# A change to a kernel

A Trainium2 kernel in Tile. Each change is traced through the code before it is run; then its result is given, and at the end why.

## The inputs

The reference program's inputs, by name, type and shape:

~~~text
x: float32 [32, 128, 128]
cond_1024: float32 [32, 128]
L0_cond_Wx: float32 [128, 512]
L0_cond_Wh: float32 [128, 512]
L0_cond_b: float32 [512]
L0_ffn_norm_weight: float32 [128]
L0_ffn_router_w: float32 [8, 128]
L0_ffn_sw1: float32 [128, 512]
L0_ffn_sb1: float32 [512]
L0_ffn_sw2: float32 [512, 128]
L0_ffn_sb2: float32 [128]
L0_ffn_ew1: float32 [8, 128, 512]
L0_ffn_eb1: float32 [8, 512]
L0_ffn_ew2: float32 [8, 512, 128]
L0_ffn_eb2: float32 [8, 128]
~~~

## The kernel

This version passes the check below. Parts that the changes do not touch are left out, as marked.

~~~python
from contextlib import ExitStack
from bisect import bisect_right
import numpy as np
import concourse.bacc as bacc
import concourse.bass as bass
import concourse.tile as _tile
from concourse import mybir
from concourse._compat import with_exitstack
from concourse.bass_utils import run_bass_kernel_spmd
from concourse.masks import make_identity, make_upper_triangular
F32 = mybir.dt.float32
F16 = mybir.dt.float16
I32 = mybir.dt.int32
AF = mybir.ActivationFunctionType
ALU = mybir.AluOpType
AX = mybir.AxisListType
N, T, D, H, E = 32, 128, 128, 512, 8
TPT = 4
NT = T // TPT
WS = 64.0
IWS = 1.0 / WS
FS = 16.0
IYS = 1.0 / (FS * FS)
W1, W2, B2, B1, WF = 1024, 0, 2048, 2176, 2184
RL = 2184
HOP = {
    ("DVE", "DVE"): 128, ("DVE", "ACT"): 130, ("ACT", "DVE"): 148, ("ACT", "ACT"): 130,
    ("DVE", "PE"): 150, ("ACT", "PE"): 160, ("PE", "ACT"): 198, ("PE", "DVE"): 198,
    ("DVE", "POOL"): 155, ("POOL", "DVE"): 80, ("ACT", "POOL"): 160, ("POOL", "ACT"): 80,
    ("POOL", "POOL"): 100, ("PE", "PE"): 0,
}
VERBOSE = False
WGAP, WFRAC = 250, 0.5
NL1, NYO, NZ = 2, 1, 3
TAIL, TL1 = (0, 1, 2), 2
PLAN = (("s", 8), ("s", 9), ("s", 8), ("s", 6), ("d", 1))
# ... lines 37 to 43 stand in the diff
NW = 5
NXB = 4
FINE = 1
class Op:
    __slots__ = ("eng", "start", "end", "fn", "lat", "seq")
class Sched:
    def __init__(self):
        self.busy = {}
        self.ops = []
    def _slot(self, eng, t, cost):
        iv = self.busy.setdefault(eng, [])
        k = max(bisect_right(iv, (t, 0)) - 1, 0)
        while k < len(iv):
            s, e = iv[k]
            if t + cost <= s:
                return t
            t = max(t, e)
            k += 1
        return t
    def hold(self, res, t0, t1):
        iv = self.busy.setdefault(res, [])
        iv.insert(bisect_right(iv, (t0, t1)), (t0, t1))
    @staticmethod
    def ready(eng, deps, war=(), after=0):
        r = after
        for d in deps:
            r = max(r, d.end + d.lat + HOP.get((d.eng, eng), 60))
        for d in war:
            r = max(r, d.end + d.lat + (0 if d.eng == eng else HOP.get((d.eng, eng), 60)))
        return r
    def op(self, eng, cost, fn, deps=(), war=(), lat=0, after=0, also=()):
        return self.any([(eng, cost, fn)], deps, war, lat, after, also)
    def any(self, alts, deps=(), war=(), lat=0, after=0, also=()):
        best = None
        for eng, cost, fn in alts:
            t = self.ready(eng, deps, war, after)
            while True:
                t1 = self._slot(eng, t, cost)
                for r in also:
                    t1 = self._slot(r, t1, cost)
# ... lines 84 to 86 left out
            if best is None or t + cost < best[0]:
                best = (t + cost, t, eng, cost, fn)
        _, t, eng, cost, fn = best
        o = Op()
        o.eng, o.start, o.end, o.fn, o.lat, o.seq = eng, t, t + cost, fn, lat, len(self.ops)
        self.hold(eng, t, t + cost)
        for r in also:
            self.hold(r, t, t + cost)
        self.ops.append(o)
        return o
    def dma(self, fn, nbytes, deps=(), war=(), sp=475, hw=450, n=1, rate=360, after=0):
        o = self.op("SP", sp * n, fn, deps, war, after=after)
        x = int(nbytes / rate)
        t = self._slot("DE", o.end - sp + hw + 650, x)
        self.hold("DE", t, t + x)
        o.lat = t + x + 900 - o.end
        return o
    def emit(self):
        for o in sorted(self.ops, key=lambda o: (o.start, o.seq)):
            o.fn()
@with_exitstack
def kernel_body(ctx, tc, x, cond, wx, wh, lb, nw, rw, sw1, sb1, sw2, sb2, ew1, eb1, ew2, eb2, out):
    nc = tc.nc
    S = Sched()
    for e in ("PE", "ACT", "DVE", "POOL", "SP"):
        S.hold(e, 0, 560)
    cp = ctx.enter_context(tc.tile_pool(name="cp", bufs=1))
    pp = ctx.enter_context(tc.tile_pool(name="pp", bufs=1, space=bass.MemoryType.PSUM))
    def sb(shape, dt, name):
        return cp.tile(shape, dt, name=name)
    def ring(n, shape, dt, name):
        return [cp.tile(shape, dt, name=f"{name}{i}") for i in range(n)]
    ident = sb([128, 128], F32, "ident")
    ident16 = sb([128, 128], F16, "ident16")
    ones16 = sb([128, 128], F16, "ones16")
# ... lines 122 to 125 left out
    lraw = ring(2, [128, 512], F32, "lraw")
    lbraw = sb([4, 128], F32, "lbraw")
    lsel = sb([36, 4], F32, "lsel")
    selx = sb([36, TPT, 3, N], F16, "selx")
    sely = sb([36, 128], F16, "sely")
# ... lines 131 to 136 left out
    RC = RL + (1024 if FULL else 0)
    recf = sb([128, E + 1, RC // 2], F32, "rec")
    rec = recf.bitcast(F16)
# ... lines 140 to 145 left out
    live = {}
    def tl(name, i, shape, dt, bufs=4):
# ... lines 148 to 159 left out
    def hl(t): return hl2(t // TPT)[:, t % TPT, :]
# ... lines 161 to 163 left out
    XB = [b.rearrange("p a b -> p (a b)")[:, 0:TPT * 3 * N].rearrange("p (s g n) -> p s g n", s=TPT, g=3) for b in XBF]
    YB = YBF.rearrange("p a (b n) -> p (a b) n", n=N)
# ... lines 166 to 206 left out
    def split(dsth, dstl, src, dep, war=(), n=512, scale=WS):
        c2 = int(69 + 0.52 * n)
        o1 = S.any([
            ("DVE", c2, lambda: nc.vector.tensor_scalar(dsth, src, scale, None, ALU.mult)),
            ("ACT", int(93 + 0.83 * n), lambda: nc.scalar.activation(dsth, src, AF.Copy, scale=scale)),
        ], [dep])
        o2 = S.op("DVE", int(69 + 1.03 * n),
                  lambda: nc.vector.scalar_tensor_tensor(dstl, src, scale, dsth, ALU.mult, ALU.subtract), [dep, o1])
        return [o1, o2]
# ... lines 216 to 220 left out
            hi.append(S.op(*(("DVE", 202, lambda s_=s_: nc.vector.tensor_scalar(dst[:, 0, s_], src[:, s_], WS, None, ALU.mult)) if alts == "D" else
                             ("ACT", 307, lambda s_=s_: nc.scalar.activation(dst[:, 0, s_], src[:, s_], AF.Copy, scale=WS))), [o]))
        for h, (d, s_) in zip(hi, ((0, slice(0, 256)), (1, slice(256, 512)))):
            lo.append(S.op("DVE", 335, lambda s_=s_: nc.vector.scalar_tensor_tensor(dst[:, 1, s_], src[:, s_], WS, dst[:, 0, s_], ALU.mult, ALU.subtract), [h]))
# ... lines 225 to 230 left out
    o_x0t = S.op("PE", 110 * CD, lambda: nc.tensor.transpose(P0, xall[:, 0, :], ident), [o_x[0], o_id])
    o_x0h = S.op("ACT", 160, lambda: nc.scalar.activation(xTl(0)[:, 0, 0, :], P0, AF.Copy), [o_x0t])
    o_x0l = S.op("DVE", 202, lambda: nc.vector.tensor_tensor(xTl(0)[:, 0, 1, :], P0, xTl(0)[:, 0, 0, :], ALU.subtract), [o_x0h])
    H0 = YO[0][:, 0:N]
    o_h0t = S.op("PE", 60 * CD, lambda: nc.tensor.transpose(H0, craw, ident[0:N, 0:N]), [o_c, o_id])
# ... lines 236 to 238 left out
        o_h0h = S.op("DVE", 102, lambda: nc.vector.tensor_copy(hh(-1), H0), [o_h0t])
        o_h0l = S.op("DVE", 102, lambda: nc.vector.tensor_tensor(hl(-1), H0, hh(-1), ALU.subtract), [o_h0h])
        o_lbh = S.op("DVE", 135, lambda: nc.vector.tensor_scalar(lb16[0:4, :], lbraw, WS, None, ALU.mult), [o_lb, o_init])
        o_lbs = S.op("DVE", 202, lambda: nc.vector.scalar_tensor_tensor(lb16[32:36, :], lbraw, WS, lb16[0:4, :], ALU.mult, ALU.subtract), [o_lbh])
# ... lines 243 to 246 left out
    zuse = {}
# ... lines 248 to 254 left out
    def xgroup(g):
        use = sum((o_xuse.get(j, []) for j in range(4 * g - 8, 4 * g - 4)), [])
        r_, x_ = xr(g), xTl(g)
        parts = [(1, 2), (2, 4)] if g == 0 else [(0, 2), (2, 4)]
        los = []
# ... lines 260 to 264 left out
            hi = S.any([("DVE", 68 + 67 * n, lambda a=a, b=b, src=src: nc.vector.tensor_copy(r_[:, a:b, 0, :], src)),
                        ("ACT", 95 + 106 * n, lambda a=a, b=b, src=src: nc.scalar.activation(r_[:, a:b, 0, :], src, AF.Copy))],
                       [o_x[4 * g + a]], o_xd.get(g - 2, []))
            lo = S.op("DVE", 69 + 133 * n, lambda a=a, b=b, src=src: nc.vector.tensor_tensor(r_[:, a:b, 1, :], src, r_[:, a:b, 0, :], ALU.subtract),
                      [hi], o_xd.get(g - 2, []))
# ... lines 270 to 281 left out
    def prefetch(j):
        xt = xTl(j // 4)[:, j % 4]
        X, Y = XB[j % 2], YB[:, (j % 4) * 4:(j % 4) * 4 + 4, :]
        pdeps = o_xt[j] + [o_lbs, o_sel] + o_wxs
        wy = [o_tanhg[j - 1]] if j % 4 == 0 and j else [o_pre[j - 1][-1]] if j else []
        def part(g, s0, s1):
# ... lines 288 to 294 left out
        by = lambda: nc.tensor.matmul(Y, lhsT=lb16, rhs=sely, start=j % 4 == 0, stop=False, skip_group_check=True)
# ... lines 296 to 300 left out
        else:
            mms.append(S.op("PE", 164, bx, pdeps, war))
            for g in range(3):
                mms.append(S.op("PE", 168, part(g, 0, 4), pdeps, war + mms))
            mms.append(S.op("PE", 224, lambda: (by(), part(3, 0, 4)()), pdeps, wy, also=("Y",)))
        o_xuse[j] = mms
        o_pre[j] = mms
    def prefetch_rest():
        xt = xTl(0)[:, 0]
        for g in range(4):
            def fn(g=g):
                for a, b in X3:
                    nc.tensor.matmul(YB[:, 1:4, :] if g == 3 else XB[0][:, 1:4, g, :], lhsT=wxl[:, a, g * 128:g * 128 + 128],
                                     rhs=xt[:, b, N:128], start=False, stop=False, skip_group_check=True)
            o_pre[0].append(S.op("PE", 250, fn, o_pre[0], o_sig[0] + [o_tanhg[0]], also=("Y",) if g == 3 else ()))
    made = {}
    def mk(name, t, inst, *old):
        inst = inst.ins
        made.setdefault((name, t), []).append(inst)
        for n, k in old:
            for i in made.get((n, k), ()):
                tc.declare_no_dep(inst, i, reason="ordered through the recurrence")
    def mm(o, l, r, stop):
        return nc.tensor.matmul(o, lhsT=l, rhs=r, start=False, stop=stop, skip_group_check=True)
# ... lines 325 to 329 left out
    def lstm_step(j, s):
# ... lines 331 to 337 left out
        def lo_fn(gs):
            def fn():
                for g in gs:
                    cs = slice(g * 128, g * 128 + 128)
                    mk('p1', t, mm(dst(j, s, g), whl[:, 0, cs], hl(t - 1), True))
            return fn
        p0 = S.op("PE", 205, hi_fn, [hh_d] + o_whs, o_pre[j])
        p1 = S.op("PE", 27, lo_fn((3,)), [hl_d, p0])
        p2 = S.op("PE", 81, lo_fn((0, 1, 2)), [hl_d, p1])
        a0 = S.op("ACT", 78, lambda: mk('a0', t, nc.scalar.activation(gt(t)[:, 2, :], dst(j, s, 3), AF.Tanh, scale=IWS), ('a0', t - 4)), [p1], war_gt.get(t - 2, []))
        a1 = S.op("ACT", 105, lambda: mk('a1', t, nc.scalar.activation(gt(t)[:, 0:2, :], XB[j % 2][:, s, 0:2, :], AF.Sigmoid, scale=IWS), ('a1', t - 4)), [p2], war_gt.get(t - 2, []))
        a2 = S.op("ACT", 78, lambda: mk('a2', t, nc.scalar.activation(gt(t)[:, 4, :], XB[j % 2][:, s, 2, :], AF.Sigmoid, scale=IWS), ('a2', t - 4)), [p2], war_gt.get(t - 2, []))
        d0 = S.op("DVE", 135, lambda: nc.vector.tensor_tensor(prod(t), gt(t)[:, 0:2, :], gt(t)[:, 2:4, :], ALU.mult), [a0, a1, c_prev])
        d1 = S.op("DVE", 102, lambda: nc.vector.tensor_tensor(gt(t + 1)[:, 3, :], prod(t)[:, 0, :], prod(t)[:, 1, :], ALU.add), [d0])
        a3 = S.op("ACT", 120, lambda: mk('a3', t, nc.scalar.activation(tnh(t), gt(t + 1)[:, 3, :], AF.Tanh), ('a3', t - 4)), [d1])
        d2 = S.op("DVE", 102, lambda: mk('d2', t, nc.vector.tensor_tensor(hh(t), gt(t)[:, 4, :], tnh(t), ALU.mult), *[('p0', t - 15 + i) for i in range(2)]), [a3, a2], [])
        d3 = S.op("DVE", 102, lambda: nc.vector.tensor_tensor(h32(t), gt(t)[:, 4, :], tnh(t), ALU.mult), [a3, a2])
        d4 = S.op("DVE", 102, lambda: mk('d4', t, nc.vector.tensor_tensor(hl(t), h32(t), hh(t), ALU.subtract), *[('p1', t - 15 + i) for i in range(2)]), [d2, d3], [])
        war_gt[t] = [d0, d3, a3]
        o_tanhg[j] = a0
        S.hold("Y", p1.start - 30, a0.end + 170)
        o_sig.setdefault(j, []).extend([a1, a2])
        c_prev, hh_d, hl_d = d1, d2, d4
        o_hs.setdefault(j, []).append(d4)
    o_xt[0] = [o_x0h, o_x0l]
    prefetch(0)
    for j in range(NT):
# ... lines 365 to 371 left out
        elif j % 8 == 4:
# ... lines 373 to 376 left out
            prefetch(j + 1)
    lstm_end = o_hs[NT - 1][-1].end
    for i, b in enumerate(TAIL):
        bank = XBF[b] if b < 2 else YBF
        (L1F if i < TL1 else YOF).append(bank if i < TL1 else bank[:, 0, :])
        (p_use if i < TL1 else y_use)[(len(L1F) if i < TL1 else len(YOF)) - 1] = {"zr": o_sig[NT - 1] + o_sig[NT - 2] + [o_tanhg[NT - 1]]}
    first = o_wxs + o_whs
    rwu = {-2: first, -1: first}
    def rec_w(e, which, k):
        src = (sw1 if e == E else ew1[e]) if which == 0 else (sw2 if e == E else ew2[e])
        stg = wraw[k % 4]
        if which == 0:
            o = ld(stg, src, 262144, (), rwu.get(k - 4, []))
            b = W1
# ... lines 391 to 397 stand in the diff
                                      ("ACT", 518, lambda: nc.scalar.activation(f, stg, AF.Copy, scale=FS))], [o])]
        return rwu[k]
    o_nw = dma(lambda: nc.sync.dma_start(nwb, nw[None, :].to_broadcast([128, D])), 65536)
    o_rr = ld(rraw, rw, 4096)
    o_b1 = dma(lambda: (nc.sync.dma_start(b1raw[0:E, :], eb1), nc.sync.dma_start(b1raw[E:E + 1, :], sb1[None, :])), 20000, n=2)
    def b2_fn():
        nc.sync.dma_start(b2raw[0:E, :], eb2)
        nc.sync.dma_start(b2raw[E:E + 1, :], sb2[None, :])
    o_b2 = dma(b2_fn, 9000, n=2)
    o_i16 = S.op("ACT", 200, lambda: nc.scalar.activation(ident16, ident, AF.Copy), [o_id])
    o_rwT = S.op("PE", 60, lambda: nc.tensor.transpose(M1[:, 0:E], rraw, ident[0:E, 0:E]), [o_rr, o_id])
    o_rwc = S.op("DVE", 80, lambda: nc.vector.tensor_copy(rwf, M1[:, 0:E]), [o_rwT])
    o_rws = split(rwt[:, 0, :], rwt[:, 1, :], rwf, o_rwc, n=8)
    o_zb2 = S.op("POOL", 1000, lambda: nc.gpsimd.memset(rec[:, :, B2:B1], 0.0))
# ... lines 412 to 414 left out
    o_b1t = S.op("PE", 240, b1t_fn, [o_b1, o_id])
    o_b1c = S.op("DVE", 120, lambda: nc.vector.tensor_scalar(
        rec[:, :, B1:WF].bitcast(F32), M1[:, 128:192].rearrange("p (c e) -> p e c", c=4)[:, 0:E + 1, :], FS, None, ALU.mult), [o_b1t])
    o_b2h = split(b2hl[:, 0, :], b2hl[:, 1, :], b2raw, o_b2, n=128, scale=FS * FS)
    def b2m_fn():
        for r in range(2):
            nc.sync.dma_start(rec[32 * r:32 * r + 1, :, B2:B1], b2hl[:, r, :])
# ... lines 422 to 424 left out
    for e in [E] + list(range(E)):
        o_rec[e] = rec_w(e, 0, kk) + rec_w(e, 1, kk + 1) + [o_b1c, o_b2s]
        kk += 2
    st = ring(4, [128, 8], F32, "st")
    n32 = ring(2, [128, D], F32, "n32")
    row = sb([128, NT, 2, D], F16, "row")
    xT = sb([128, NT, 2, 128], F16, "xT")
    prob = ring(3, [128, KB, E], F32, "prob")
    tk = ring(2, [128, 5, KB, E], F32, "tk")
    tv = ring(2, [128, 6, KB], F32, "tv")
    m12 = ring(2, [128, KB, E], F16, "m12")
    zr = ring(NZ, [128, 4, 128], F32, "zr")
    zh = ring(NZ, [128, 4, 128], F16, "zh")
# ... lines 438 to 470 stand in the diff
    def consts_fn():
# ... lines 472 to 481 stand in the diff
        zs = []
        for b0 in range(0, NB_[c], LG):
            n = min(LG, NB_[c] - b0)
            zs.append(dma(lambda b0=b0, n=n: nc.sync.dma_start(
                XS[c][b0 * 128:(b0 + n) * 128, :].rearrange("(p k) d -> p (k d)", p=128), zero[:, 0:n * 256]), n * 65536, [o_k], after=when))
        return zs
    tp_war, tr_war, rt_war, rk_war = [o_b1c], [o_b1c], [], []
    n32_war = {}
    o_tp = {}
    def tstage(j):
        nonlocal tp_war
        s_ = st[j % 4]
        r_, n_ = row[:, j], n32[j % 2]
        def tp_fn():
            for k, h in enumerate((hh2(j), hl2(j))):
                nc.tensor.matmul(M1[:, 0:128], lhsT=h.rearrange("p t n -> p (t n)"), rhs=ident16, start=(k == 0), stop=(k == 1))
        tp = S.op("PE", 112, tp_fn, o_hs[j] + [o_i16], tp_war)
        o_tp[j] = tp
        sq = S.op("ACT", 251, lambda: nc.scalar.activation(junk, M1[:, 0:128], AF.Square, accum_out=s_[:, 0:1]), [tp])
        def rs_fn():
            g = nc.gpsimd
            g.tensor_scalar(s_[:, 1:2], s_[:, 0:1], 1.0 / D, 1e-8, ALU.mult, ALU.add)
            g.tensor_tensor(s_[:, 2:3], s_[:, 1:2], mhalf, ALU.pow)
            g.tensor_tensor(s_[:, 3:4], s_[:, 2:3], s_[:, 2:3], ALU.mult)
            g.tensor_tensor(s_[:, 4:5], s_[:, 3:4], s_[:, 1:2], ALU.mult)
            g.tensor_scalar(s_[:, 5:6], s_[:, 4:5], -0.5, 1.5, ALU.mult, ALU.add)
            g.tensor_tensor(s_[:, 6:7], s_[:, 2:3], s_[:, 5:6], ALU.mult)
        rs = S.op("POOL", 1300, rs_fn, [sq, o_id])
        nm = S.op("DVE", 263, lambda: nc.vector.scalar_tensor_tensor(n_, M1[:, 0:128], s_[:, 6:7], nwb, ALU.mult, ALU.mult), [rs, tp, o_nw], n32_war.get(j - 2, []))
        tp_war = [sq, nm]
        hi = S.any([("DVE", 135, lambda: nc.vector.tensor_copy(r_[:, 0, :], n_)),
                    ("ACT", 200, lambda: nc.scalar.activation(r_[:, 0, :], n_, AF.Copy))], [nm])
        lo = S.op("DVE", 202, lambda: nc.vector.tensor_tensor(r_[:, 1, :], n_, r_[:, 0, :], ALU.subtract), [hi])
        n32_war[j] = [hi, lo]
        return [hi, lo]
    def router(js, rows, pr, row_users, dt):
        nonlocal tr_war, rt_war
        j0, kb = js[0], len(js)
        evs = {}
        if dt:
            o = dma(lambda: nc.sync.dma_start_transpose(out=xT[:, j0:j0 + kb].rearrange("p j h d -> p (j h) d"),
                                                        in_=row[:, j0:j0 + kb].rearrange("p j h d -> p (j h d)")),
                    65536 * kb, sum((rows[j] for j in js), []), sp=1244, hw=625, rate=292)
            evs = {j: o for j in js}
        else:
            for j in js:
# ... lines 528 to 530 left out
                tr = S.op("PE", 112, tr_fn, rows[j] + [o_i16], tr_war)
                evs[j] = S.any([("ACT", 265, lambda j=j: nc.scalar.activation(xT[:, j].rearrange("p h d -> p (h d)"), MTR, AF.Copy)),
                                ("DVE", 200, lambda j=j: nc.vector.tensor_copy(xT[:, j].rearrange("p h d -> p (h d)"), MTR))], [tr])
                tr_war = [evs[j]]
        RT = M1[:, 256:256 + kb * E]
        def rt_fn():
            for i, j in enumerate(js):
                for k, (a, b) in enumerate(((0, 0), (0, 1), (1, 0))):
                    nc.tensor.matmul(RT[:, i * E:i * E + E], lhsT=xT[:, j, a, :], rhs=rwt[:, b, :],
                                     start=(k == 0 and i == 0), stop=(k == 2), skip_group_check=True)
        rt = S.op("PE", 76 * kb, rt_fn, list(evs.values()) + o_rws, rt_war)
        sg = S.op("ACT", 52 + 7 * kb, lambda: nc.scalar.activation(pr.rearrange("p k e -> p (k e)"), RT, AF.Sigmoid, scale=IWS), [rt], row_users)
        rt_war = [sg]
        return evs, sg
    nbatch = [0]
    bwar = {}
    def batch(tiles, i0, sgs, ch, c, dense):
        nonlocal rk_war
        ib = nbatch[0]
        nbatch[0] += 1
# ... lines 551 to 557 stand in the diff
        cost = 69 + n
        def bc(a):
            return a.unsqueeze(2).to_broadcast([128, kb, E])
        revb = rev.unsqueeze(1).to_broadcast([128, kb, E])
        last = list(sgs) + [o_id]
        pw = bwar.get(ib - 2, [])
        def d(fn, c=cost):
            nonlocal last
            o = S.op("DVE", c, fn, last, pw)
            last = [o]
            return o
        d(lambda: v.tensor_reduce(V[:, 0, :], P, AX.X, ALU.max))
        d(lambda: v.tensor_tensor(K[:, 0], P, bc(V[:, 0, :]), ALU.is_equal))
        d(lambda: v.tensor_tensor(K[:, 1], K[:, 0], revb, ALU.mult))
        d(lambda: v.tensor_reduce(V[:, 1, :], K[:, 1], AX.X, ALU.max))
        d(lambda: v.tensor_tensor(M[:, 0], revb, bc(V[:, 1, :]), ALU.is_equal))
        oP = d(lambda: v.scalar_tensor_tensor(K[:, 2], M[:, 0], -2.0, P, ALU.mult, ALU.add))
        d(lambda: v.tensor_reduce(V[:, 2, :], K[:, 2], AX.X, ALU.max))
        d(lambda: v.tensor_tensor(K[:, 3], K[:, 2], bc(V[:, 2, :]), ALU.is_equal))
        d(lambda: v.tensor_tensor(K[:, 4], K[:, 3], revb, ALU.mult))
        d(lambda: v.tensor_reduce(V[:, 3, :], K[:, 4], AX.X, ALU.max))
        oM = d(lambda: v.tensor_tensor(M[:, 1], revb, bc(V[:, 3, :]), ALU.is_equal))
        res = {"P": [oP]}
        use = [oM]
        if not dense:
            omh = d(lambda: v.tensor_tensor(Mh, M[:, 0], M[:, 1], ALU.add))
            RK = M1[:, 384:384 + n]
            CT = M1[:, 384 + n:384 + n + E]
            def rk_fn():
                nc.tensor.matmul(RK, lhsT=tri, rhs=Mh.rearrange("p k e -> p (k e)"), start=True, stop=False, skip_group_check=True)
                for i in range(kb):
                    if i + 1 < kb:
                        nc.tensor.matmul(RK[:, (i + 1) * E:], lhsT=ones16, rhs=Mh[:, i:i + 1, :].to_broadcast([128, kb - 1 - i, E]),
# ... lines 591 to 607 stand in the diff
        d(lambda: v.tensor_tensor(w_all[:, j0:j0 + kb, 0], V[:, 0, :], V[:, 5, :], ALU.mult), 75)
        ow = d(lambda: v.tensor_tensor(w_all[:, j0:j0 + kb, 1], V[:, 2, :], V[:, 5, :], ALU.mult), 75)
        res["w"] = ow
        if dense:
            cb = comb[ib % 2]
            sc = w_all[:, j0, :]
            d(lambda: v.tensor_scalar(K[:, 3, 0, :], M[:, 1, 0, :], sc[:, 1:2], IYS, ALU.mult, ALU.mult))
            d(lambda: v.tensor_scalar(K[:, 4, 0, :], M[:, 0, 0, :], sc[:, 0:1], IYS, ALU.mult, ALU.mult))
            ow = S.op("DVE", cost, lambda: v.tensor_tensor(cb, K[:, 4, 0, :], K[:, 3, 0, :], ALU.add), last, comb_use.get(ib - 2, []))
            comb_use[ib] = []
# ... lines 618 to 631 stand in the diff
        late = front > lstm_end
        ip, P = pick(L1F if late else L1, p_use)
        iy, y = pick(YOF if late else YO, y_use)
        pu, py = p_use.get(ip, {}), y_use.get(iy, {})
        l1, zo = [], []
        b1v = rc[:, b1:b1 + 8].bitcast(F32)
        TRI = ((0, 0), (0, 1), (1, 0))
        for c in range(4):
            def l1_fn(c, ks):
                for k in ks:
                    a, b = TRI[k]
                    nc.tensor.matmul(P[:, c, :], lhsT=rc[:, a * 512 + c * 128 + w1:a * 512 + c * 128 + w1 + 128], rhs=xt[:, b, :],
                                     start=(k == 0 and c == 0), stop=(k == 2), skip_group_check=True)
            for ks in ((0,), (1,), (2,)) if FINE else ((0, 1, 2),):
                l1.append(S.op("PE", 56 * len(ks), lambda c=c, ks=ks: l1_fn(c, ks), list(xdeps) + list(rdeps), pu.get("zr", []) + l1[-1:]))
        for c in range(4):
            zo.append(S.any([("ACT", 251, lambda c=c: nc.scalar.activation(zr_[:, c, :], P[:, c, :], AF.Relu, bias=b1v[:, c:c + 1])),
# ... lines 649 to 655 stand in the diff
                       zo[2 * q:2 * q + 2], pz.get("l2", []))
            lo = S.op("DVE", 335, lambda sl=sl: nc.vector.tensor_tensor(zl_[:, sl, :], zr_[:, sl, :], zh_[:, sl, :], ALU.subtract), [hi], pz.get("l2", []))
# ... lines 658 to 686 stand in the diff
            l1, _, e = unit(xT[:, j], [ev], rec[:, E, :], o_rec[E],
                            [("DVE", 200, lambda y: nc.vector.scalar_tensor_tensor(xall[:, j, :], y, IYS, xall[:, j, :], ALU.mult, ALU.add))],
                            ([o_x[j]], o_xuse0[j]))
            base_op[j] = e
            return l1
        return go
    def dense(j, ev, e, res):
        def go():
            cb = res["comb"]
            l1, _, o = unit(xT[:, j], [ev], rec[:, e, :], o_rec[e],
                            [("DVE", 263, lambda y: nc.vector.scalar_tensor_tensor(xall[:, j, :], y, cb[:, e:e + 1], xall[:, j, :], ALU.mult, ALU.add))],
                            ([base_op[j], res["w"]], []))
            base_op[j] = o
            comb_use[res['ib']].append(o)
            if e == E - 1:
                store(j, o)
            return l1
        return go
# ... lines 705 to 746 stand in the diff
    def blocks(c, ch):
        B = NB_[c]
        thunks = []
        for b0 in range(0, B, LG):
# ... lines 751 to 757 stand in the diff
        def go():
            if q == 0:
                g = gr["g"] = gidx[0]
                gidx[0] += 1
                xt_ = xbT[g % NXB]
                gr["x"] = dma(lambda: nc.sync.dma_start_transpose(out=xt_[:, :, 0:n * 128], in_=XS[c][b0 * 128:(b0 + n) * 128, :]),
# ... lines 764 to 770 stand in the diff
                i = bcount[0]
                bcount[0] += 1
# ... lines 773 to 782 stand in the diff
            if b >= E:
                buse[i] = l2[-1:]
            gr["ev"].append(e)
            gr["l1"] += l1[-1:]
            if q == n - 1:
                guse_x[g] = gr["l1"]
                os_ = dma(lambda: nc.sync.dma_start(YS[c][b0 * 128:(b0 + n) * 128, :].rearrange("(k p) d -> p k d", p=128), y_[:, 0:n, :]),
                          65536 * n, gr["ev"])
                yuse[g] = [os_]
                ch["ys"].append(os_)
            return l1
        return go
    gcount = [0]
    guse = {}
    def combine(c, j, ch):
        i = gcount[0]
        gcount[0] += 1
        g_ = gg[i % 4]
        gs = []
        for a in range(2):
            gs.append(S.op("POOL", 1040, lambda a=a: nc.gpsimd.indirect_dma_start(
                out=g_[:, a, :], out_offset=None, in_=YS[c][:, :],
                in_offset=bass.IndirectOffsetOnAxis(ap=slot_all[:, j, a:a + 1], axis=0)), ch["ys"] + [ch["pos"]], guse.get(i - 4, []), lat=1750))
        c1 = S.op("DVE", 263, lambda: nc.vector.scalar_tensor_tensor(xall[:, j, :], g_[:, 0, :], w_all[:, j, 0:1], xall[:, j, :], ALU.mult, ALU.add), [gs[0], ch["w"][j], base_op[j]])
# ... lines 807 to 816 stand in the diff
    tiles = []
    for c, (mode, k) in enumerate(PLAN):
        j0 = sum(q for _, q in PLAN[:c])
        tiles += [(j0 + i, c, i, mode, k) for i in range(k)]
    chunks = {}
    cur = []
# ... lines 823 to 829 stand in the diff
        ch = chunks[c]
        ch["rows"][j] = tstage(j)
        cur.append(j)
        if mode == "s" and len(cur) < KB and i < k - 1:
            return
        js, kb = cur, len(cur)
        cur = []
# ... lines 837 to 854 stand in the diff
                        out=XS[c][:, :], out_offset=bass.IndirectOffsetOnAxis(ap=slot_all[:, jj, a:a + 1], axis=0),
                        in_=row[:, jj].rearrange("p h d -> p (h d)"), in_offset=None).ins
# ... lines 857 to 873 stand in the diff
    nxt = 0
    while nxt < NT or queue:
        if nxt < NT:
            due = o_hs[max(nxt - LOOK, 0)][-1].end
            if not queue or front >= due or min(q[0] for q in queue) >= due:
                route(*tiles[nxt])
                nxt += 1
                continue
        place_next()
        combine_ready()
    combine_ready()
    WARM = pp.tile([128, 96], F32, name="WARM")
    def wmm(n):
        for _ in range(n):
            nc.tensor.matmul(WARM, lhsT=ones16, rhs=ones16[:, 0:96], start=True, stop=True, skip_group_check=True)
    pe = list(S.busy["PE"])
    end = o_hs[NT - 1][-1].end
    HAM = 3413
    lim = 2 * HAM
    t = o_init.end + 170
    for a, b in pe:
        for cold in (1, 0):
            g0, g1 = (t, min(a, lim)) if cold else (max(t, lim), a)
            if cold and g1 - g0 > 120:
                n = int((g1 - g0 - 40) / 80)
                S.op("PE", 80 * n, lambda n=n: wmm(n), [o_init], after=g0)
            if not cold and g1 < end and g1 - g0 > WGAP:
                n = int(WFRAC * (g1 - g0) / 43)
                S.op("PE", 43 * n, lambda n=n: wmm(n), [o_init], after=g0)
        t = max(t, b)
    if VERBOSE:
        print("lstm end", o_hs[NT - 1][-1].end, "model end", max(o.end + o.lat for o in S.ops))
        for e in ("PE", "ACT", "DVE", "POOL", "SP", "DE"):
# ... lines 907 to 919 left out
~~~

## The check

Each version is built for the chip and then run in the instruction-level simulator with its race detector on. The run must end, and the outputs must be finite and agree with the reference within bounds. A version can fail by a data race, a semaphore race, a deadlock, NaN or inf, wrong values, a read of memory that it has not written, or a refusal by the build. The simulator fills memory that was never written with NaN and refuses most reads of bytes that still belong to an earlier tile. Tile gives a tile its slot at its first write; tiles of one tag take their slots in the order in which the code first writes them, while other ready work may be reordered; a deadlock over slots is found when the kernel is built.

## Change 1, to the kernel above

~~~diff
--- before.py
+++ after.py
@@ -37,7 +37,9 @@
 LOOK = 1
 FULL = True
 F_UNTIL = 245000
-PAT = (1, 1)
+PAT = (2,)
+PATL = (0,)
+SLK = 500
 DT = (1, 0)
 KB = 4
 LG = 4
@@ -391,7 +393,12 @@
         else:
             o = dma(lambda: nc.sync.dma_start(stg.rearrange("p (c o) -> p c o", c=4), src.rearrange("(c p) o -> p c o", p=128)), 262144, (), rwu.get(k - 4, []))
             b = W2
-        rwu[k] = split(rec[:, e, b:b + 512], rec[:, e, b + 512:b + 1024], stg, o, scale=FS)
+        r = rec[:, e, b:b + 1024]
+        if which:
+            r = r.rearrange("p (q h n) -> p q h n", q=2, h=2)
+            rwu[k] = split(r[:, :, 0, :], r[:, :, 1, :], stg.rearrange("p (q n) -> p q n", q=2), o, scale=FS)
+        else:
+            rwu[k] = split(r[:, 0:512], r[:, 512:1024], stg, o, scale=FS)
         if which and FULL:
             f = rec[:, e, WF:RC].bitcast(F32)
             rwu[k] = rwu[k] + [S.any([("DVE", 335, lambda: nc.vector.tensor_scalar(f, stg, FS, None, ALU.mult)),
@@ -438,33 +445,37 @@
     zl = ring(NZ, [128, 4, 128], F16, "zl")
     w_all = sb([128, NT, 2], F32, "w_all")
     comb = ring(2, [128, E], F32, "comb")
-    nbase = ring(3, [128, E], F32, "nbase")
-    nb0 = sb([128, E], F32, "nb0")
-    dk = sb([128, E], F32, "dk")
-    thr = sb([128, E], F32, "thr")
+    st0 = sb([128, 5, E], F32, "st0")
+    ia0 = sb([128, E], F32, "ia0")
+    stt = ring(3, [128, 5, E], F32, "stt")
     tri = sb([128, 128], F16, "tri")
     SCH = [(c, k) for c, (m, k) in enumerate(PLAN) if m == "s"]
     NB_ = {c: 2 * k + 7 for c, k in SCH}
     MB = max(NB_.values(), default=9) - E
     KM = max([k for _, k in SCH], default=1)
-    biota = sb([1, MB, E], F32, "biota")
+    biota = sb([1, MB], F32, "biota")
     one8 = sb([128, E], F32, "one8")
     zero = sb([128, LG * 256], F16, "zero")
     dm = sb([1, 1], F32, "dm")
-    msel = {c: sb([128, 2, k, E], F32, f"msel{c}") for c, (m, k) in enumerate(PLAN)}
-    rkall = {c: sb([128, k, E], F32, f"rkall{c}") for c, k in SCH}
-    prod8 = sb([128, 2, KM, E], F32, "prod8")
-    posf = sb([128, 2, KM], F32, "posf")
+    msel = ring(2, [128, 2, KB, E], F32, "msel")
+    rkall = ring(2, [128, KB, E], F32, "rkall")
+    rg = ring(2, [128, KB, E], F32, "rg")
+    NBT = {c: -(-k // KB) for c, k in SCH}
+    iaall = {c: sb([128, NBT[c], E], F32, f"ia{c}") for c, _ in SCH}
+    prod8 = ring(2, [128, 2, KB, E], F32, "prod8")
+    posf = ring(2, [128, 2, KB], F32, "posf")
     slot_all = sb([128, NT, 2], I32, "slot_all")
     wbuf = ring(NW, [128, RL // 2], F32, "wbuf")
     xbT = ring(NXB, [128, 2, LG * 128], F16, "xbT")
     yb = ring(3, [128, LG, D], F32, "yb")
     gg = ring(4, [128, 2, D], F32, "gg")
     tabi = {c: sb([1, NB_[c] - E], I32, f"tabi{c}") for c, _ in SCH}
-    tsi = sb([128, 2, E], I32, "tsi")
-    tsf = sb([128, 4, E], F32, "tsf")
-    tsg = sb([1, MB, E], F32, "tsg")
+    MT = max(NBT.values(), default=1)
+    tsi = ring(2, [128, 2, E], I32, "tsi")
+    tsf = ring(2, [128, 5, E], F32, "tsf")
+    tsg = sb([1, MB, MT * E], F32, "tsg")
     tsb = sb([1, MB], F32, "tsb")
+    tbi = sb([1, MB], I32, "tbi")
     dp = ctx.enter_context(tc.tile_pool(name="dp", bufs=1, space=bass.MemoryType.DRAM))
     XS = {c: dp.tile([NB_[c] * 128, 2 * D], F16, name=f"XS{c}") for c, _ in SCH}
     YS = {c: dp.tile([NB_[c] * 128, D], F32, name=f"YS{c}") for c, _ in SCH}
@@ -472,10 +483,10 @@
         g = nc.gpsimd
         g.memset(zero, 0.0)
         make_upper_triangular(nc, tri, 1.0, diag=False)
-        g.iota(nb0, [[128, E]], base=0, channel_multiplier=0, allow_small_or_imprecise_dtypes=True)
-        g.iota(thr, [[128, E]], base=128, channel_multiplier=0, allow_small_or_imprecise_dtypes=True)
-        g.iota(dk, [[-128, E]], base=896, channel_multiplier=0, allow_small_or_imprecise_dtypes=True)
-        g.iota(biota, [[1, MB], [0, E]], base=0, channel_multiplier=0, allow_small_or_imprecise_dtypes=True)
+        for r, (base, step) in enumerate(((0, 0), (0, 128), (0, 128), (1, 0), (128, 128))):
+            g.iota(st0[:, r, :], [[step, E]], base=base, channel_multiplier=0, allow_small_or_imprecise_dtypes=True)
+        g.memset(ia0, float(E))
+        g.iota(biota, [[1, MB]], base=E, channel_multiplier=0, allow_small_or_imprecise_dtypes=True)
         g.memset(one8, 1.0)
     o_k = S.op("POOL", 3200, consts_fn)
     def zfill(c, when):
@@ -551,7 +562,7 @@
         kb = len(tiles)
         j0 = tiles[0]
         P = prob[ib % 3][:, 0:kb, :]
-        K, V, M = tk[ib % 2][:, :, 0:kb, :], tv[ib % 2][:, :, 0:kb], msel[c][:, :, i0:i0 + kb, :]
+        K, V, M = tk[ib % 2][:, :, 0:kb, :], tv[ib % 2][:, :, 0:kb], msel[ib % 2][:, :, 0:kb, :]
         Mh = m12[ib % 2][:, 0:kb, :]
         v = nc.vector
         n = kb * E
@@ -591,17 +602,44 @@
                                          start=False, stop=False, skip_group_check=True)
                     nc.tensor.matmul(CT, lhsT=ones16, rhs=Mh[:, i, :], start=False, stop=(i == kb - 1), skip_group_check=True)
             rk = S.op("PE", 52 * kb, rk_fn, [omh, o_k], rk_war + pw)
-            nin, nout = ch["nb"], nbase[ib % 3]
-            R = rkall[c][:, i0:i0 + kb, :]
-            oR = S.op("DVE", cost, lambda: v.tensor_tensor(R, RK.rearrange("p (k e) -> p k e", e=E),
-                                                          nin.unsqueeze(1).to_broadcast([128, kb, E]), ALU.add), [rk, ch["nb_op"]])
-            oN = S.op("DVE", 77, lambda: v.tensor_tensor(nout, CT, nin, ALU.add), [rk, ch["nb_op"]], nb_use.get(ib - 3, []))
+            si, so = ch["state"], stt[ib % 3]
+            IAi, IA = ch["ia"], iaall[c][:, ch["nbt"], :]
+            ch["nbt"] += 1
+            R = rkall[ib % 2][:, 0:kb, :]
+            G, pr, pf = rg[ib % 2][:, 0:kb, :], prod8[ib % 2][:, :, 0:kb, :], posf[ib % 2][:, :, 0:kb]
+            ti, tf = tsi[ib % 2], tsf[ib % 2]
+            CNT, OFF, COF, X1, THR = range(5)
+            prev = ch["st_op"]
+            def kbc(a):
+                return a.unsqueeze(1).to_broadcast([128, kb, E])
+            last = [rk] + prev
+            oR = d(lambda: v.tensor_tensor(R, RK.rearrange("p (k e) -> p k e", e=E), kbc(si[:, COF, :]), ALU.add))
+            last = [rk] + prev
+            d(lambda: v.scalar_tensor_tensor(ti[:, 0, :], CT, -1.0, si[:, CNT, :], ALU.add, ALU.add), 77)
+            oN = S.op("DVE", 77, lambda: v.tensor_tensor(so[:, CNT, :], CT, si[:, CNT, :], ALU.add), [rk] + prev)
+            d(lambda: v.tensor_single_scalar(ti[:, 1, :], ti[:, 0, :], 7, ALU.arith_shift_right), 77)
+            d(lambda: v.tensor_scalar(so[:, X1, :], ti[:, 1, :], 1.0, 1.0, ALU.add, ALU.max), 77)
+            d(lambda: v.tensor_tensor(tf[:, 0, :], so[:, X1, :], si[:, X1, :], ALU.subtract), 77)
+            d(lambda: v.tensor_tensor_scan(tf[:, 1, :], one8, tf[:, 0, :], 0.0, ALU.mult, ALU.add), 80)
+            oI = d(lambda: v.tensor_tensor(IA, tf[:, 1, :], IAi[:, E - 1:E].to_broadcast([128, E]), ALU.add), 77)
+            d(lambda: v.tensor_tensor(tf[:, 2, :], IA, so[:, X1, :], ALU.subtract), 77)
+            oD = d(lambda: v.scalar_tensor_tensor(tf[:, 3, :], tf[:, 2, :], 128.0, si[:, OFF, :], ALU.mult, ALU.subtract), 77)
+            G0 = S.op("DVE", cost, lambda: v.tensor_tensor(G, R, kbc(si[:, THR, :]), ALU.is_ge), [oR] + prev)
+            last = [G0, oD]
+            d(lambda: v.tensor_tensor(G, G, kbc(tf[:, 3, :]), ALU.mult))
+            d(lambda: v.tensor_tensor(R, R, G, ALU.add))
+            d(lambda: v.tensor_tensor(pr, M, R.unsqueeze(1).to_broadcast([128, 2, kb, E]), ALU.mult), 69 + 2 * n)
+            d(lambda: v.tensor_reduce(pf, pr, AX.X, ALU.add), 69 + 2 * n)
+            res["pos"] = d(lambda: v.tensor_copy(slot_all[:, j0:j0 + kb, :].rearrange("p k a -> p a k"), pf), 80)
+            last = [oD]
+            d(lambda: v.scalar_tensor_tensor(tf[:, 4, :], tf[:, 0, :], 0.0, tf[:, 3, :], ALU.is_gt, ALU.mult), 77)
+            oO = d(lambda: v.tensor_tensor(so[:, OFF, :], si[:, OFF, :], tf[:, 4, :], ALU.add), 77)
+            oC = S.op("DVE", 77, lambda: v.tensor_tensor(so[:, COF, :], so[:, CNT, :], so[:, OFF, :], ALU.add), [oO, oN])
+            oT = S.op("DVE", 77, lambda: v.scalar_tensor_tensor(so[:, THR, :], so[:, X1, :], 128.0, so[:, OFF, :], ALU.mult, ALU.add), [oO])
             rk_war = [oR, oN]
-            nb_use[ib - 1] = [oR, oN]
-            nb_use[ib] = []
-            ch["nb"], ch["nb_op"] = nout, oN
-            ch["sel"] += [oR, oN, oM]
-            use += [rk]
+            ch["state"], ch["ia"] = so, IA
+            ch["st_op"] = [oC, oT, oI]
+            use += [rk, res["pos"], oT]
         last = [oM]
         d(lambda: v.scalar_tensor_tensor(V[:, 4, :], V[:, 0, :], 1e-6, V[:, 2, :], ALU.add, ALU.add), 75)
         d(lambda: v.reciprocal(V[:, 5, :], V[:, 4, :]), 80)
@@ -618,14 +656,14 @@
             res["w"], res["comb"], res["ib"] = ow, cb, ib
         bwar[ib] = use + [ow]
         return res
-    nb_use, comb_use = {}, {}
+    comb_use = {}
     queue = []
     front = 0
     ucount = [0]
     def unit(xt, xdeps, rc, rdeps, evac, evdeps, part=None):
-        full = mode_of() if part is None else part
-        off = W1 if part else 0
-        w1, b2, b1, wf = W1 - off, B2 - off, B1 - off, WF - off
+        m = mode_of() if part is None else part
+        off = 512 * m if part else 0
+        w1, b2, b1 = W1 - off, B2 - off, B1 - off
         u = ucount[0]
         ucount[0] += 1
         zr_, zh_, zl_, pz = zr[u % NZ], zh[u % NZ], zl[u % NZ], zuse.get(u - NZ, {})
@@ -649,7 +687,7 @@
                              ("DVE", 263, lambda c=c: nc.vector.tensor_scalar(zr_[:, c, :], P[:, c, :], b1v[:, c:c + 1], 0.0, ALU.add, ALU.max))],
                             l1[-1:], pz.get("hl", []) + zo[-1:]))
         los = []
-        for q in range(0 if full else 2):
+        for q in range(m, 2):
             sl = slice(2 * q, 2 * q + 2)
             hi = S.any([("DVE", 202, lambda sl=sl: nc.vector.tensor_copy(zh_[:, sl, :], zr_[:, sl, :])),
                         ("ACT", 307, lambda sl=sl: nc.scalar.activation(zh_[:, sl, :], zr_[:, sl, :], AF.Copy))],
@@ -658,29 +696,31 @@
             los += [hi, lo]
         l2 = []
         for c in range(4):
-            def mm2(c, k):
+            q, full = c // 2, c // 2 < m
+            def mm2(c, k, q=q, full=full):
                 if full:
-                    nc.tensor.matmul(y, lhsT=zr_[:, c, :], rhs=rc[:, wf:wf + 1024].bitcast(F32)[:, c * 128:c * 128 + 128],
-                                     start=(c == 0), stop=False, skip_group_check=True)
+                    o = WF - off + q * 512 + c % 2 * 256
+                    nc.tensor.matmul(y, lhsT=zr_[:, c, :], rhs=rc[:, o:o + 256].bitcast(F32), start=(c == 0), stop=False, skip_group_check=True)
                 else:
-                    a, b = ((zh_, W2), (zh_, W2 + 512), (zl_, W2))[k]
-                    nc.tensor.matmul(y, lhsT=a[:, c, :], rhs=rc[:, b + c * 128:b + c * 128 + 128],
-                                     start=(k == 0 and c == 0), stop=False, skip_group_check=True)
+                    o = q * 512 - off + c % 2 * 128
+                    a, b = ((zh_, o), (zh_, o + 256), (zl_, o))[k]
+                    nc.tensor.matmul(y, lhsT=a[:, c, :], rhs=rc[:, b:b + 128], start=(k == 0 and c == 0), stop=False, skip_group_check=True)
             for ks in ((0,),) if full else ((0,), (1,), (2,)) if FINE else ((0, 1, 2),):
                 if full:
                     dd = [zo[c]]
                 else:
-                    dd = los[2 * (c // 2):2 * (c // 2) + (2 if 2 in ks else 1)]
-                l2.append(S.op("PE", 218 if full else 56 * len(ks), lambda c=c, ks=ks: [mm2(c, k) for k in ks], dd + list(rdeps), py.get("ev", []) + l2[-1:]))
+                    dd = los[2 * (q - m):2 * (q - m) + (2 if 2 in ks else 1)]
+                l2.append(S.op("PE", 218 if full else 56 * len(ks), lambda c=c, ks=ks, f=mm2: [f(c, k) for k in ks], dd + list(rdeps), py.get("ev", []) + l2[-1:]))
         l2.append(S.op("PE", 56, lambda: nc.tensor.matmul(y, lhsT=ones16, rhs=rc[:, b2:b2 + 128], start=False, stop=True, skip_group_check=True),
                        list(rdeps), l2[-1:]))
         p_use[ip] = {"zr": zo}
-        zuse[u] = {"hl": l2[-1:] if full else los, "l2": l2[-1:]}
+        zuse[u] = {"hl": (l2[-1:] if m else []) + los, "l2": l2[-1:]}
         ev = S.any([(e, c, (lambda f=f: f(y))) for e, c, f in evac], [l2[-1]] + list(evdeps[0]), evdeps[1])
         y_use[iy] = {"ev": [ev]}
         return l1, l2, ev
     def mode_of():
-        return FULL and front < F_UNTIL and bool(PAT[ucount[0] % len(PAT)])
+        p = PAT if front < F_UNTIL else PATL
+        return p[ucount[0] % len(p)]
     base_op = {}
     def shared(j, ev):
         def go():
@@ -705,42 +745,25 @@
     def store(j, o):
         dma(lambda: nc.sync.dma_start(out[:, TPT * j:TPT * j + TPT, :].rearrange("n t d -> t n d"), xall[:, j, :]), 65536, [o], sp=650, hw=625)
     pos_war = []
-    def dispatch(c, j0, k, ch):
+    def table(c, ch):
         nonlocal pos_war
         v = nc.vector
-        B = NB_[c] - E
-        bio = biota[:, 0:B, :]
-        M, R = msel[c], rkall[c]
-        pr, pf = prod8[:, :, 0:k, :], posf[:, :, 0:k]
-        G, Q = pr[:, 0], pr[:, 1]
-        nb, ti = ch["nb"], tabi[c]
-        Gb, Bf = tsg[:, 0:B, :], tsb[:, 0:B]
-        last = list(ch["sel"]) + [o_k]
+        B, w = NB_[c] - E, NBT[c] * E
+        ti = tabi[c]
+        Gb, Bf, Bi = tsg[:, 0:B, 0:w], tsb[:, 0:B], tbi[:, 0:B]
+        last = ch["st_op"] + [o_k]
         war = list(pos_war)
         def d(fn, cst):
             nonlocal last
             last = [S.op("DVE", cst, fn, last, war)]
             return last[0]
-        def kbc(a):
-            return a.unsqueeze(1).to_broadcast([128, k, E])
-        d(lambda: v.scalar_tensor_tensor(tsi[:, 0, :], nb, -1.0, nb0, ALU.add, ALU.subtract), 77)
-        d(lambda: v.tensor_single_scalar(tsi[:, 1, :], tsi[:, 0, :], 7, ALU.arith_shift_right), 77)
-        d(lambda: v.tensor_scalar(tsf[:, 0, :], tsi[:, 1, :], 0.0, None, ALU.max), 77)
-        oc = d(lambda: v.tensor_tensor_scan(tsf[:, 1, :], one8, tsf[:, 0, :], 0.0, ALU.mult, ALU.add), 80)
-        d(lambda: v.tensor_tensor(tsf[:, 2, :], tsf[:, 1, :], tsf[:, 0, :], ALU.subtract), 77)
-        d(lambda: v.scalar_tensor_tensor(tsf[:, 3, :], tsf[:, 2, :], 128.0, dk, ALU.mult, ALU.add), 77)
-        d(lambda: v.tensor_tensor(G, R, kbc(thr), ALU.is_ge), 69 + 8 * k)
-        d(lambda: v.tensor_tensor(Q, G, kbc(tsf[:, 3, :]), ALU.mult), 69 + 8 * k)
-        d(lambda: v.tensor_tensor(R, R, Q, ALU.add), 69 + 8 * k)
-        d(lambda: v.tensor_tensor(pr, M, R.unsqueeze(1).to_broadcast([128, 2, k, E]), ALU.mult), 69 + 16 * k)
-        d(lambda: v.tensor_reduce(pf, pr, AX.X, ALU.add), 69 + 16 * k)
-        op_ = d(lambda: v.tensor_copy(slot_all[:, j0:j0 + k, :].rearrange("p k a -> p a k"), pf), 69 + 2 * k)
-        last = [oc]
-        d(lambda: v.tensor_tensor(Gb, tsf[0:1, 1, :].unsqueeze(1).to_broadcast([1, B, E]), bio, ALU.is_le), 69 + 8 * B)
-        d(lambda: v.tensor_reduce(Bf, Gb, AX.X, ALU.add), 69 + 8 * B)
-        ot = d(lambda: v.tensor_scalar(ti, Bf, float(E - 1), None, ALU.min), 69 + B)
-        pos_war = [op_, ot]
-        return op_, ot
+        ia = iaall[c][0:1].rearrange("p t e -> p (t e)").unsqueeze(1).to_broadcast([1, B, w])
+        d(lambda: v.tensor_tensor(Gb, ia, biota[:, 0:B].unsqueeze(2).to_broadcast([1, B, w]), ALU.is_le), 69 + w * B)
+        d(lambda: v.tensor_reduce(Bf, Gb, AX.X, ALU.add), 69 + w * B)
+        d(lambda: v.tensor_copy(Bi, Bf), 69 + B)
+        ot = d(lambda: v.tensor_single_scalar(ti, Bi, E - 1, ALU.bitwise_and), 69 + B)
+        pos_war = [ot]
+        return ot
     bcount = [0]
     buse, yuse, guse_x = {}, {}, {}
     gidx = [0]
@@ -751,7 +774,7 @@
             n = min(LG, B - b0)
             gr = {"ev": [], "l1": []}
             for q in range(n):
-                thunks.append((b0 + q, block(c, b0, q, n, gr, ch)))
+                thunks.append((b0 + q, block(c, b0, q, n, gr, ch), gr))
         return thunks
     def block(c, b0, q, n, gr, ch):
         b = b0 + q
@@ -764,7 +787,7 @@
                               65536 * n, ch["scat"], guse_x.get(g - NXB, []), sp=1244 if n > 1 else 1175, hw=625, rate=292)
             g = gr["g"]
             xt_, y_ = xbT[g % NXB], yb[g % 3]
-            full = mode_of()
+            m = mode_of()
             if b < E:
                 rc, rd, part = rec[:, b, :], o_rec[b], None
             else:
@@ -773,10 +796,10 @@
                 w_ = wbuf[i % NW]
                 def ldw():
                     r = nc.values_load(tabi[c][0:1, b - E:b - E + 1], [mybir.EngineType.SP], min_val=0, max_val=E - 1,
-                                       skip_runtime_bounds_check_because="the table is a count of comparisons with 8 sums, cut at 7")
-                    nc.sync.dma_start(w_, recf[:, bass.ds(r, 1), (W1 if full else 0) // 2:(RC if full else RL) // 2].rearrange("p o r -> p (o r)"))
+                                       skip_runtime_bounds_check_because="the low three bits of a count")
+                    nc.sync.dma_start(w_, recf[:, bass.ds(r, 1), 256 * m:256 * m + RL // 2].rearrange("p o r -> p (o r)"))
                 ow = dma(ldw, 559000, [ch["tw"]] + sum((o_rec[e] for e in range(E)), []), buse.get(i - NW, []), sp=1042, hw=1017)
-                rc, rd, part = w_.bitcast(F16), [ow], full
+                rc, rd, part = w_.bitcast(F16), [ow], m
             l1, l2, e = unit(xt_[:, :, q * 128:q * 128 + 128], [gr["x"]], rc, rd,
                              [("ACT", 160, lambda y: nc.scalar.activation(y_[:, q, :], y, AF.Copy, scale=IYS)),
                               ("DVE", 202, lambda y: nc.vector.tensor_scalar(y_[:, q, :], y, IYS, None, ALU.mult))], ([], yuse.get(g - 3, [])), part)
@@ -807,10 +830,27 @@
         c2 = S.op("DVE", 263, lambda: nc.vector.scalar_tensor_tensor(xall[:, j, :], g_[:, 1, :], w_all[:, j, 1:2], xall[:, j, :], ALU.mult, ALU.add), [gs[1], c1])
         guse[i] = [c1, c2]
         store(j, c2)
+    def dyn_est():
+        i = bcount[0]
+        t = max([o.end for o in buse.get(i - NW, [])] + [0])
+        t = S._slot("SP", max(t, front - 15000), 1042)
+        return S._slot("DE", t + 1667, 1553) + 2453
+    def open_(q):
+        g = gidx[0]
+        return q[4] is None or "g" in q[4][1] or (q[4][0] == 0 and all(g - r < 0 or g - r in guse_x for r in (NXB, 3)))
     def place_next():
         nonlocal front
-        rdy = [q for q in queue if q[0] <= front]
-        q = min(rdy, key=lambda q: q[1]) if rdy else min(queue, key=lambda q: (q[0], q[1]))
+        can = [q for q in queue if open_(q)]
+        rdy = [q for q in can if q[0] <= front]
+        st = [q for q in rdy if q[3] == 0]
+        dy = [q for q in rdy if q[3] == 1]
+        key = lambda q: q[1]
+        if st and dy:
+            q = min(dy, key=key) if dyn_est() <= front + SLK else min(st, key=key)
+        elif rdy:
+            q = min(rdy, key=key)
+        else:
+            q = min(can, key=lambda q: (q[0], q[1]))
         queue.remove(q)
         l1 = q[2]()
         front = max(front, l1[0].start)
@@ -823,7 +863,7 @@
     def route(j, c, i, mode, k):
         nonlocal cur
         if i == 0:
-            chunks[c] = {"nb": nb0, "nb_op": o_k, "sel": [], "scat": [], "w": {}, "ys": [], "rows": {}, "k": k,
+            chunks[c] = {"state": st0, "ia": ia0, "nbt": 0, "st_op": [o_k], "scat": [], "w": {}, "ys": [], "rows": {}, "k": k,
                          "left": NB_.get(c, 0), "tiles": range(j, j + k)}
             if mode == "s":
                 chunks[c]["zero"] = zfill(c, front)
@@ -837,18 +877,16 @@
         ib = nbatch[0]
         evs, sg = router(js, ch["rows"], prob[ib % 3][:, 0:kb, :], bwar.get(ib - 3, []), DT[0] if mode == "s" else DT[1])
         for q in js:
-            queue.append((evs[q].end + evs[q].lat + 200, 100 + q, shared(q, evs[q])))
+            queue.append((evs[q].end + evs[q].lat + 200, 100 + q, shared(q, evs[q]), 0, None))
         res = batch(js, i + 1 - kb, [sg], ch, c, mode == "d")
         if mode == "d":
             for e in range(E):
-                queue.append((max(evs[j].end + evs[j].lat, res["w"].end) + 200, 300 + j, dense(j, evs[j], e, res)))
+                queue.append((max(evs[j].end + evs[j].lat, res["w"].end) + 200, 300 + j, dense(j, evs[j], e, res), 0, None))
             return
         for q in js:
             ch["w"][q] = res["w"]
-        if i < k - 1:
-            return
-        ch["pos"], ch["tw"] = dispatch(c, j - k + 1, k, ch)
-        for jj in ch["tiles"]:
+        ch["pos"] = res["pos"]
+        for jj in js:
             for a in range(2):
                 def sc_fn(jj=jj, a=a):
                     z = nc.gpsimd.indirect_dma_start(
@@ -857,17 +895,20 @@
                     tc.declare_no_dep(z, group=f"xs{c}", reason="other rows")
                     tc.add_to_no_dep_group(f"xs{c}", z)
                     nc.gpsimd.memset(dm, 0.0)
-                ch["scat"].append(S.op("POOL", 1080, sc_fn, [ch["pos"]] + ch["rows"][jj] + ch["zero"], lat=1750))
+                ch["scat"].append(S.op("POOL", 1080, sc_fn, [res["pos"]] + ch["rows"][jj] + ch["zero"], lat=1750))
+        if i < k - 1:
+            return
+        ch["tw"] = table(c, ch)
         rdy = max(o.end + o.lat for o in ch["scat"]) + 3500
-        for b, f in blocks(c, ch):
+        for b, f, gr in blocks(c, ch):
             def go(f=f, ch=ch):
                 r = f()
                 ch["left"] -= 1
                 return r
-            queue.append((rdy, 10 + c, go))
+            queue.append((rdy, 10 + c, go, int(b >= E), (b % LG, gr)))
     def combine_ready():
         for c, ch in chunks.items():
-            if c in NB_ and ch["left"] == 0 and "out" not in ch and all(j in base_op for j in ch["tiles"]) and "pos" in ch:
+            if c in NB_ and ch["left"] == 0 and "out" not in ch and all(j in base_op for j in ch["tiles"]) and "tw" in ch:
                 ch["out"] = True
                 for j in ch["tiles"]:
                     combine(c, j, ch)
~~~

### Trace

1. Diff in order.
 - Constants: `PAT`, `PATL`, `SLK`.
 - `rec_w`: the W2 area of `rec` becomes (q, hi/lo, 256).
 - Tiles: `nbase`, `nb0`, `dk`, `thr` go. `st0`, `ia0`, `stt`, `rg`, `iaall`, `tbi` come. `msel`, `rkall`, `prod8`, `posf`, `tsi`, `tsf` become rings of 2.
 - `consts_fn`: five iotas into `st0`, a memset of `ia0`, a one-dimensional `biota`.
 - `batch`: a running slot state; slots are computed per batch.
 - `unit`: the mode m is 0, 1 or 2, with new offsets.
 - `dispatch` becomes `table`. `block` loads a window of `rec` that depends on m.
 - `place_next`: `open_` and `dyn_est`. `route`: scatters are issued per batch.

2. W2 layout. `stg` is [128, 512], viewed as (2, 256). q=0 puts hi at 0..255 and lo at 256..511; q=1 puts hi at 512..767 and lo at 768..1023. The reader uses `o = q * 512 - off + c % 2 * 128` and `o + 256`. For c=0, off=0: 0 and 256. For c=3: 640 and 896, which are columns 128..255 of q=1 hi and lo. The layouts agree.

3. The window `256 * m:256 * m + RL // 2`, counted in halves, is 0..2184 for m=0, 512..2696 for m=1 and 1024..3208 for m=2. RC = 2184+1024 = 3208, so the last window ends exactly at the end of the row. With m=2, off=1024, W1 reads at 0 and the fp32 part at 2184-1024 = 1160; for c=3 the offset is 1160+512+256 = 1928, ending at 2184. All of it lies inside `wbuf`. With part=0, off is 0, and the window also starts at 0.

4. Accumulation in y: for m=2, c=0 has `start=(c == 0)`; for m=0 only k=0, c=0 starts. There is one start per group, and it is the first in the `l2` chain. `los[2 * (q - m):...]` for m=0, q=1 gives indices 2 and 3, both present. `mm2` is bound through `f=mm2`, so the late closure takes the right function.

5. Is the slot arithmetic right? Take the start state for e=2: CNT=0, OFF=256, COF=256, X1=1, THR=384. Suppose CT=200 in the first batch: (199>>7)+1 = 2, so one new block. If experts 0 and 1 add none, IA[2] = 8+1 = 9. tf2 = 9-2 = 7, and tf3 = 7*128-256 = 640. A token at rank 128 has R=384, which is at least THR, so R becomes 1024, block 8, row 0. The new OFF is 896 and THR is 256+896 = 1152. With CT=0, -1>>7 = -1, and the max holds X1 at 1. The numbers close. The block total equals the sum of max(1, ceil(n/128)), at most 2k+7.

6. Table: entries (t, e) of IA do not decrease, so the count of `ia <= 8+b` is the index 8t+e of the owner; its low three bits are e. Batches: k=8 gives 2, k=9 gives 4+4+1 = 3, k=6 gives 2, matching `-(-k // KB)`. For a block beyond the last allocation the count is 16 or 24, which masks to 0, a legal expert.

7. Operands: `ti[:, 0, :]` takes one PSUM input, CT, beside an SBUF input. `RK` is likewise the only PSUM input of `oR`. The Trainium skill allows at most one PSUM tensor input for VectorE, so both are legal. The bitwise operation has int32 in and out, where bits pass raw.

8. Does the model order keep the ring buffers intact? `bwar` holds rk, pos, oT and ow; R, G, pr and pf are consumed before pos, and tf[4] before oT. In `stt`, three slots separate a write from the si reads of batch ib-2, and oO carries `pw`. No early overwrite appears.

9. `open_`: can `can` be empty? A group that has started keeps its members open because "g" is in its dict. A new group waits only on groups g-4 and g-3, whose members are open. An open entry therefore remains.

10. New names against old ones. `ring` builds `name=f"{name}{i}"`, and all these tiles live in `cp`, with `bufs=1`. The context line `st = ring(4, [128, 8], F32, "st")` makes the names st0, st1, st2, st3. The added line is `st0 = sb([128, 5, E], F32, "st0")`: same pool, same name. Next, `ia0 = sb([128, E], F32, "ia0")` stands against `iaall = {c: sb([128, NBT[c], E], F32, f"ia{c}") ...}`, which for c=0 also makes "ia0". Does the name serve as the tag? `sb` and `ring` pass nothing but the name, and their `cp` tiles come from the same lines in these helpers. If one common tag served them all, one slot would have to hold ident, rec and the rest at once, which cannot work. So the name separates the slots, and two tiles of one name share one slot.

11. Follow "ia0". `g.memset(ia0, float(E))` in `consts_fn` writes first and takes the slot. Its readers are the first batches of chunks 0, 1, 2 and 3, through `"ia": ia0`. In the first batch of chunk 0, `oI` writes `IA = iaall[c][:, ch["nbt"], :]` and reads `IAi[:, E - 1:E]`, which is `ia0`. This is the first write of the tile `iaall[0]`, so it needs the slot, and the slot is freed only once every reader of `ia0` is done. One of those readers is this same instruction; others are in chunks 1 to 3, later on the same DVE stream. The instruction waits on itself.

12. Follow "st0". The iotas write the constant `st0`. The first write of `st[0]` is `sq` in `tstage(0)`, through `accum_out=s_[:, 0:1]`. It waits until the last reader of the constant is done. The reader `oR` of batch 0 needs rk, from the masks, from the router, from `rows`, from `nm`, which reads `s_[:, 6:7]` of the same `st[0]`. That is a second cycle. With the opposite first-write order, the iotas on POOL would wait for all uses of `st[0]`, up to tstage(28), while `rs_fn` operations queue behind them on POOL. That order closes no better.

13. Other new names: stt0..2, rg0..1, tsi0..1, tsf0..1, msel0..1, rkall0..1, prod80..1, posf0..1 and tbi meet no printed neighbour; ia1..3 are alone. Space: msel falls from 2048 to 512 bytes per partition and rkall from 992 to 256, while tsg grows from 544 to 1632, so the total does not grow.

14. Weighing: the slot arithmetic, record windows and table hold. The two name collisions put a live constant and a live buffer into one slot of a pool with one buffer per tag. The ia0 cycle is certain on every schedule, since the second tile's first write reads the first tile. The remaining doubt is whether the builder rejects the repeated name outright or tells the tiles apart some other way; the printed lines do not show that. The forecast is a deadlock over slots, found at build.

Verdict before the run: it deadlocks (chance of passing: 8 in 100).

### Result

The version deadlocked.

~~~text
DeadlockException: Deadlock detected!
Tile st0_99 (needed by I-568, InstActivation from kernel.py::511) is waiting for a slot of tag 'st0' (without tag= or offset=, a tile's tag is its name) of pool 'cp' (bufs=1); all of that tag's slots are held by st0_128.
If the tiles on a line above must be live at the same time, raise bufs= for their tag or give some of them another tag.
  line 958, in kernel: with _tile.TileContext(nc) as tc:
~~~

## Trying a fix

Steps 10 and 12 found this fault: tag 'st0' of pool 'cp' (bufs=1) is held by st0_128 while I-568, an InstActivation, needs it for st0_99. Step 11 names the same slip in "ia0". Each constant needs a name of its own; the variables can stay.

~~~diff
--- before.py
+++ after.py
@@ -446,6 +446,6 @@
     w_all = sb([128, NT, 2], F32, "w_all")
     comb = ring(2, [128, E], F32, "comb")
-    st0 = sb([128, 5, E], F32, "st0")
-    ia0 = sb([128, E], F32, "ia0")
+    st0 = sb([128, 5, E], F32, "slotinit")
+    ia0 = sb([128, E], F32, "allocinit")
     stt = ring(3, [128, 5, E], F32, "stt")
     tri = sb([128, 128], F16, "tri")
~~~

The two constants get slots that no ring or table shares, so neither waits for another tile's last use. The cost is 160 and 32 bytes per partition, less than what the smaller msel and rkall free. The slot arithmetic, windows and table were recounted without a fault. The open risk is a second fault that the build stopped before reaching: a race around the per-batch scatters, or a collision with a name in a left-out line. Chance of passing: 77 in 100.

The patched version passed the check.

The pass confirms that nothing else in the version fails the check once both constants have their own names; it did not happen on a chip, where the patched version was not run. The patch cures the fault and gives up nothing of the change. It adds no ordering and costs two small slots. The `allocinit` line was not tested alone, so the run does not prove it was needed. No other printed name collides.

## Why change 1 failed

The message states the deciding rule: without `tag=` or `offset=`, a tile's tag is its name. Where that tag has `bufs=1`, as here in pool `cp`, a name is therefore one slot.

Before the change no printed pair met. The constant `nb0` stood beside the ring `nbase`, whose tiles are `nbase0` to `nbase2`, and `f"msel{c}"` and `f"rkall{c}"` had no single tile of the same name.

On a chip. The build stops while the instructions are being ordered, so no program exists and nothing reaches a chip.

The trace in hindsight. Step 12 decided it and holds: the iotas take the slot, `sq` waits, and the first batch needs `st[0]` through `nm`. Steps 10 and 11 hold too. The `ia0` cycle was never run by itself; the code supports it, and the patched version removes it.

Recounted and holding: the windows ending at 2184, 2696 and 3208, the expert 2 example (640, 1024, 1152), batches 2, 3, 2 and 2, and `tsg` from 544 to 1632 bytes.

Step 10 inferred the tag rule, since `sb` shows no tag. The result settles that and step 14's doubt whether a repeated name is rejected outright or told apart: it shares the slot.

To carry over. When a change adds tiles through helpers that build names such as `f"{name}{i}"`, expand every generated name and compare it with every other name, single or generated, in the same pool. Where more tiles share a name than `bufs` gives slots, and they have no `tag=` or `offset=`, check whether a later tile's first write must come before, or in the same instruction as, a last use of the tile whose slot it needs.
